# Delta phase: key-token loads get their own semaphore pair, with the start-up loads and the first weight loads reordered

A Trainium2 kernel in raw Bass, reviewed for correctness before it was run.

## The reference

~~~python
import numpy as np
import jax
import jax.numpy as jnp
def _softmax(x, axis=-1):
    return jax.nn.softmax(x, axis=axis)
def _gelu(x):
    return jax.nn.gelu(x, approximate=True)
def _silu(x):
    return jax.nn.silu(x)
def _sigmoid(x):
    return jax.nn.sigmoid(x)
def _layernorm(x, axis=-1, eps=1e-05):
    m = jnp.mean(x, axis=axis, keepdims=True)
    v = jnp.var(x, axis=axis, keepdims=True)
    return (x - m) / jnp.sqrt(v + eps)
def _scatter_add(tgt, idx, src, axis=0):
    return tgt.at[idx].add(src)
def _segment_sum(src, seg, n):
    return jax.ops.segment_sum(src, seg, n)
kernel_name = 'mk_seq_postln_d1_jaxref_r4_667b9b'
def setup_inputs(seed: int=0):
    np.random.seed(seed)
    _w = jnp.asarray
    def _L0_attn_setup():
        import jax, jax.numpy as jnp
        import numpy as np
        from jax.scipy.linalg import solve_triangular
        B, L, D, H = (1, 512, 256, 4)
        DK = DV = D // H
        CONV = 4
        FIR_S, FIR_M, FIR_L = (3, 15, 63)
        CHUNK = 32
        def _l2norm(x):
            return x * jax.lax.rsqrt(jnp.sum(x * x, -1, keepdims=True) + 1e-06)
        def _short_conv(x, w):
            K = w.shape[-1]
            l = x.shape[1]
            xp = jnp.pad(x, ((0, 0), (K - 1, 0), (0, 0)))
            y = sum((xp[:, j:j + l, :] * w[:, j] for j in range(K)))
            return jax.nn.silu(y)
        def _fir(x, filt):
            b, l, h, d = x.shape
            K = filt.shape[-1]
            xf = jnp.transpose(x.reshape(b, l, h * d), (0, 2, 1))
            y = jax.lax.conv_general_dilated(xf, filt.reshape(h * d, 1, K), (1,), [(K - 1, 0)], feature_group_count=h * d)
            return jnp.transpose(y, (0, 2, 1)).reshape(b, l, h, d)
        def _delta_rule_chunkwise(q, k, v, beta):
            b, h, Lq, dk = q.shape
            c = CHUNK
            n = Lq // c
            q = _l2norm(q)
            k = _l2norm(k)
            v = v * beta[..., None]
            kb = k * beta[..., None]
            rs = lambda t: t.reshape(b, h, n, c, t.shape[-1])
            qc, kc, vc, kbc = (rs(q), rs(k), rs(v), rs(kb))
            tri_strict = jnp.tril(jnp.ones((c, c), bool), -1)
            A = jnp.where(tri_strict, -(kbc @ jnp.swapaxes(kc, -1, -2)), 0.0)
            eye = jnp.eye(c, dtype=q.dtype)
            M = eye - A
            T = solve_triangular(M, jnp.broadcast_to(eye, M.shape), lower=True)
            u = T @ vc
            w = T @ kbc
            causal = jnp.tril(jnp.ones((c, c), bool))
            def step(S, inp):
                q_i, k_i, u_i, w_i = inp
                attn = jnp.where(causal, q_i @ jnp.swapaxes(k_i, -1, -2), 0.0)
                u_adj = u_i - w_i @ S
                o_i = q_i @ S + attn @ u_adj
                return (S + jnp.swapaxes(k_i, -1, -2) @ u_adj, o_i)
            S0 = jnp.zeros((b, h, dk, v.shape[-1]), q.dtype)
            mv = lambda t: jnp.moveaxis(t, 2, 0)
            _, o = jax.lax.scan(step, S0, (mv(qc), mv(kc), mv(u), mv(w)))
            return jnp.moveaxis(o, 0, 2).reshape(b, h, Lq, -1)
        def _rmsnorm(x, w, eps=1e-05):
            return x * jax.lax.rsqrt(jnp.mean(x * x, -1, keepdims=True) + eps) * w
        key = jax.random.key(seed)
        ks = jax.random.split(key, 16)
        wn = lambda k, shape, s: jax.random.normal(k, shape, jnp.float32) * s
        def fir_init(k, K):
            f = jnp.zeros((H, DV, K), jnp.float32).at[..., -1].set(1.0)
            return f + wn(k, (H, DV, K), 0.01)
        return {'hidden_states': jax.random.normal(ks[0], (B, L, D), jnp.float32), 'Wq': wn(ks[1], (D, D), 0.02), 'Wk': wn(ks[2], (D, D), 0.02), 'Wv': wn(ks[3], (D, D), 0.02), 'Wb': wn(ks[4], (H, D), 0.02), 'conv_q': wn(ks[5], (D, CONV), 0.1), 'conv_k': wn(ks[6], (D, CONV), 0.1), 'conv_v': wn(ks[7], (D, CONV), 0.1), 'fir_s': fir_init(ks[8], FIR_S), 'fir_m': fir_init(ks[9], FIR_M), 'fir_l': fir_init(ks[10], FIR_L), 'gate_w': wn(ks[11], (H, 5, D), 1.0 / np.sqrt(D)), 'gate_b': jnp.zeros((H, 5), jnp.float32), 'log_temp': jnp.zeros((H, 1), jnp.float32), 'eps_param': jnp.full((H, 1), 0.02, jnp.float32), 'norm_w': jnp.ones((DV,), jnp.float32), 'Wo': wn(ks[12], (D, D), 0.02)}
    _L0_attn_in = _L0_attn_setup()
    def _L0_ffn_setup():
        import jax, jax.numpy as jnp
        import numpy as np
        D_IN, D_HID = (256, 1024)
        def _ternary(key, shape):
            return jax.random.randint(key, shape, -1, 2).astype(jnp.float32)
        def _tlin(x, w, s):
            return jnp.einsum('bsi,oi->bso', x, w) * s
        key = jax.random.key(seed)
        ks = jax.random.split(key, 12)
        inv = lambda fan: 1.0 / np.sqrt(fan).astype(np.float32)
        return {'x': jax.random.normal(ks[0], (4, 512, D_IN), dtype=jnp.float32), 'w1_w': _ternary(ks[1], (D_HID, D_IN)), 'w1_s': jax.random.uniform(ks[2], (D_HID,), dtype=jnp.float32) * inv(D_IN), 'w2_w': _ternary(ks[3], (D_HID, D_IN)), 'w2_s': jax.random.uniform(ks[4], (D_HID,), dtype=jnp.float32) * inv(D_IN), 'h1_w': _ternary(ks[5], (D_HID, D_HID)), 'h1_s': jax.random.uniform(ks[6], (D_HID,), dtype=jnp.float32) * inv(D_HID), 'h2_w': _ternary(ks[7], (D_HID, D_HID)), 'h2_s': jax.random.uniform(ks[8], (D_HID,), dtype=jnp.float32) * inv(D_HID), 'w3_w': _ternary(ks[9], (D_IN, D_HID)), 'w3_s': jax.random.uniform(ks[10], (D_IN,), dtype=jnp.float32) * inv(D_HID)}
    _L0_ffn_in = _L0_ffn_setup()
    _d = {'L0_attn_hidden_states': _L0_attn_in['hidden_states'], 'L0_attn_Wq': _L0_attn_in['Wq'], 'L0_attn_Wk': _L0_attn_in['Wk'], 'L0_attn_Wv': _L0_attn_in['Wv'], 'L0_attn_Wb': _L0_attn_in['Wb'], 'L0_attn_conv_q': _L0_attn_in['conv_q'], 'L0_attn_conv_k': _L0_attn_in['conv_k'], 'L0_attn_conv_v': _L0_attn_in['conv_v'], 'L0_attn_fir_s': _L0_attn_in['fir_s'], 'L0_attn_fir_m': _L0_attn_in['fir_m'], 'L0_attn_fir_l': _L0_attn_in['fir_l'], 'L0_attn_gate_w': _L0_attn_in['gate_w'], 'L0_attn_gate_b': _L0_attn_in['gate_b'], 'L0_attn_log_temp': _L0_attn_in['log_temp'], 'L0_attn_eps_param': _L0_attn_in['eps_param'], 'L0_attn_norm_w': _L0_attn_in['norm_w'], 'L0_attn_Wo': _L0_attn_in['Wo'], 'L0_ffn_w1_w': _L0_ffn_in['w1_w'], 'L0_ffn_w1_s': _L0_ffn_in['w1_s'], 'L0_ffn_w2_w': _L0_ffn_in['w2_w'], 'L0_ffn_w2_s': _L0_ffn_in['w2_s'], 'L0_ffn_h1_w': _L0_ffn_in['h1_w'], 'L0_ffn_h1_s': _L0_ffn_in['h1_s'], 'L0_ffn_h2_w': _L0_ffn_in['h2_w'], 'L0_ffn_h2_s': _L0_ffn_in['h2_s'], 'L0_ffn_w3_w': _L0_ffn_in['w3_w'], 'L0_ffn_w3_s': _L0_ffn_in['w3_s']}
    _x0 = _d['L0_attn_hidden_states']
    _d['L0_attn_hidden_states'] = jax.random.normal(jax.random.fold_in(jax.random.key(seed), 1), (4, 2048, 256), dtype=_x0.dtype)
    del _x0
    return _d
def reference(L0_attn_hidden_states, L0_attn_Wq, L0_attn_Wk, L0_attn_Wv, L0_attn_Wb, L0_attn_conv_q, L0_attn_conv_k, L0_attn_conv_v, L0_attn_fir_s, L0_attn_fir_m, L0_attn_fir_l, L0_attn_gate_w, L0_attn_gate_b, L0_attn_log_temp, L0_attn_eps_param, L0_attn_norm_w, L0_attn_Wo, L0_ffn_w1_w, L0_ffn_w1_s, L0_ffn_w2_w, L0_ffn_w2_s, L0_ffn_h1_w, L0_ffn_h1_s, L0_ffn_h2_w, L0_ffn_h2_s, L0_ffn_w3_w, L0_ffn_w3_s):
    def _L0_attn_ref(hidden_states, Wq, Wk, Wv, Wb, conv_q, conv_k, conv_v, fir_s, fir_m, fir_l, gate_w, gate_b, log_temp, eps_param, norm_w, Wo):
        import jax, jax.numpy as jnp
        import numpy as np
        from jax.scipy.linalg import solve_triangular
        B, L, D, H = (1, 512, 256, 4)
        DK = DV = D // H
        CONV = 4
        FIR_S, FIR_M, FIR_L = (3, 15, 63)
        CHUNK = 32
        def _l2norm(x):
            return x * jax.lax.rsqrt(jnp.sum(x * x, -1, keepdims=True) + 1e-06)
        def _short_conv(x, w):
            K = w.shape[-1]
            l = x.shape[1]
            xp = jnp.pad(x, ((0, 0), (K - 1, 0), (0, 0)))
            y = sum((xp[:, j:j + l, :] * w[:, j] for j in range(K)))
            return jax.nn.silu(y)
        def _fir(x, filt):
            b, l, h, d = x.shape
            K = filt.shape[-1]
            xf = jnp.transpose(x.reshape(b, l, h * d), (0, 2, 1))
            y = jax.lax.conv_general_dilated(xf, filt.reshape(h * d, 1, K), (1,), [(K - 1, 0)], feature_group_count=h * d)
            return jnp.transpose(y, (0, 2, 1)).reshape(b, l, h, d)
        def _delta_rule_chunkwise(q, k, v, beta):
            b, h, Lq, dk = q.shape
            c = CHUNK
            n = Lq // c
            q = _l2norm(q)
            k = _l2norm(k)
            v = v * beta[..., None]
            kb = k * beta[..., None]
            rs = lambda t: t.reshape(b, h, n, c, t.shape[-1])
            qc, kc, vc, kbc = (rs(q), rs(k), rs(v), rs(kb))
            tri_strict = jnp.tril(jnp.ones((c, c), bool), -1)
            A = jnp.where(tri_strict, -(kbc @ jnp.swapaxes(kc, -1, -2)), 0.0)
            eye = jnp.eye(c, dtype=q.dtype)
            M = eye - A
            T = solve_triangular(M, jnp.broadcast_to(eye, M.shape), lower=True)
            u = T @ vc
            w = T @ kbc
            causal = jnp.tril(jnp.ones((c, c), bool))
            def step(S, inp):
                q_i, k_i, u_i, w_i = inp
                attn = jnp.where(causal, q_i @ jnp.swapaxes(k_i, -1, -2), 0.0)
                u_adj = u_i - w_i @ S
                o_i = q_i @ S + attn @ u_adj
                return (S + jnp.swapaxes(k_i, -1, -2) @ u_adj, o_i)
            S0 = jnp.zeros((b, h, dk, v.shape[-1]), q.dtype)
            mv = lambda t: jnp.moveaxis(t, 2, 0)
            _, o = jax.lax.scan(step, S0, (mv(qc), mv(kc), mv(u), mv(w)))
            return jnp.moveaxis(o, 0, 2).reshape(b, h, Lq, -1)
        def _rmsnorm(x, w, eps=1e-05):
            return x * jax.lax.rsqrt(jnp.mean(x * x, -1, keepdims=True) + eps) * w
        b, l, d = hidden_states.shape
        q = _short_conv(hidden_states @ Wq.T, conv_q).reshape(b, l, H, DK)
        k = _short_conv(hidden_states @ Wk.T, conv_k).reshape(b, l, H, DK)
        v_direct = _short_conv(hidden_states @ Wv.T, conv_v).reshape(b, l, H, DV)
        beta = jax.nn.sigmoid(hidden_states @ Wb.T)
        tp = lambda t: jnp.transpose(t, (0, 2, 1, 3))
        delta_out = tp(_delta_rule_chunkwise(tp(q), tp(k), tp(v_direct), jnp.transpose(beta, (0, 2, 1))))
        local_s = _fir(v_direct, fir_s)
        local_m = _fir(v_direct, fir_m)
        local_l = _fir(v_direct, fir_l)
        logits = jnp.einsum('bld,hpd->blhp', hidden_states, gate_w) + gate_b
        temp = jnp.exp(log_temp).reshape(1, 1, H, 1)
        probs = jax.nn.softmax(logits / temp, -1)
        eps = jnp.clip(eps_param, 0.0, 0.2).reshape(1, 1, H, 1)
        probs = probs * (1.0 - 5.0 * eps) + eps
        o = probs[..., 0:1] * local_s + probs[..., 1:2] * local_m + probs[..., 2:3] * local_l + probs[..., 3:4] * delta_out + probs[..., 4:5] * v_direct
        o = _rmsnorm(o, norm_w)
        return o.reshape(b, l, H * DV) @ Wo.T
    def _L0_ffn_ref(x, w1_w, w1_s, w2_w, w2_s, h1_w, h1_s, h2_w, h2_s, w3_w, w3_s):
        import jax, jax.numpy as jnp
        import numpy as np
        D_IN, D_HID = (256, 1024)
        def _ternary(key, shape):
            return jax.random.randint(key, shape, -1, 2).astype(jnp.float32)
        def _tlin(x, w, s):
            return jnp.einsum('bsi,oi->bso', x, w) * s
        h = jax.nn.silu(_tlin(x, w1_w, w1_s)) * _tlin(x, w2_w, w2_s)
        h = jax.nn.gelu(_tlin(h, h1_w, h1_s), approximate=False)
        h = jax.nn.gelu(_tlin(h, h2_w, h2_s), approximate=False)
        return _tlin(h, w3_w, w3_s)
    x = L0_attn_hidden_states
    x = _layernorm(x + _L0_attn_ref(x, L0_attn_Wq, L0_attn_Wk, L0_attn_Wv, L0_attn_Wb, L0_attn_conv_q, L0_attn_conv_k, L0_attn_conv_v, L0_attn_fir_s, L0_attn_fir_m, L0_attn_fir_l, L0_attn_gate_w, L0_attn_gate_b, L0_attn_log_temp, L0_attn_eps_param, L0_attn_norm_w, L0_attn_Wo), axis=-1)
    x = _layernorm(x + _L0_ffn_ref(x, L0_ffn_w1_w, L0_ffn_w1_s, L0_ffn_w2_w, L0_ffn_w2_s, L0_ffn_h1_w, L0_ffn_h1_s, L0_ffn_h2_w, L0_ffn_h2_s, L0_ffn_w3_w, L0_ffn_w3_s), axis=-1)
    return x
_drawn_inputs = setup_inputs
def setup_inputs(seed=0):
    import zlib
    import numpy as np
    out = dict(_drawn_inputs(seed))
    spreads = {'L0_attn_gate_b': (0.0, 0.721),
     'L0_attn_log_temp': (0.0, 0.8),
     'L0_attn_eps_param': (0.019999999552965164, 0.6),
     'L0_attn_norm_w': (1.0, 0.2)}
    factors = {'L0_attn_Wb': 4.478,
     'L0_ffn_w1_w': 8.0,
     'L0_ffn_w1_s': 8.0,
     'L0_ffn_w2_w': 8.0,
     'L0_ffn_w2_s': 8.0,
     'L0_ffn_h1_w': 8.0,
     'L0_ffn_h1_s': 8.0,
     'L0_ffn_h2_w': 8.0,
     'L0_ffn_h2_s': 8.0,
     'L0_ffn_w3_w': 8.0,
     'L0_ffn_w3_s': 8.0}
    for name, (base, spread) in spreads.items():
        noise = np.random.default_rng([zlib.crc32(name.encode()), seed]).standard_normal(out[name].shape)
        drawn = base * np.exp(spread * noise) if base else spread * noise
        out[name] = jnp.asarray(drawn.astype(out[name].dtype))
    for name, factor in factors.items():
        out[name] = (out[name] * factor).astype(out[name].dtype)
    return out
~~~

## The kernel before

This version passed the check below.

Parts that the change does not touch are left out, as marked.

~~~python
import concourse.bass as bass
from concourse import mybir
from contextlib import ExitStack
f32 = mybir.dt.float32
f32r = mybir.dt.float32r
i32 = mybir.dt.int32
ALU = mybir.AluOpType
ACT = mybir.ActivationFunctionType
AX = mybir.AxisListType
P = 128
BATCH, SEQ, D, HEADS = 4, 2048, 256, 4
DK = D // HEADS
KT = D // P
STEPS = SEQ // P
TOK = BATCH * P
CONV = 4
HALO = CONV - 1
XW = P + HALO
FIRS = (3, 15, 63)
NF = len(FIRS)
WIN = 64
FIRPAD = 3 * WIN
FCH = 4
TCH = 8
NTOE = 3
SHORT = (64 + 1 - FIRS[1]) // 16 * 16
CH = 32
NQ = P // CH
BH = BATCH * KT
NS = 2 * BH
GRP = STEPS * NS
SLOTS = GRP * NQ // P
PARTS = 4
PART_STEPS = STEPS // PARTS
PSLOTS = SLOTS // PARTS
PGRP = GRP // PARTS
EARLY = 2
EARLY_COLS = {7: (0, 1, 8), 8: (0, 8, 14), 9: (0, 14, 20), 10: (0, 20, 31),
              11: (1, 1, 8), 12: (1, 8, 14), 13: (1, 14, 20), 14: (1, 20, 26), 15: (1, 26, 31)}
HID = 1024
HT = HID // P
NGATE = HEADS * 5
NRAW = NGATE + HEADS + HEADS
LN_EPS = 1e-5
L2_EPS = 1e-6
C_ID, C_ATT, C_SEL, C_END = 0, P, P + P // 2, P + P // 2 + 2
HALVES = (slice(0, P // 2), slice(P // 2, P))
W1, W2, H1, H2, W3 = 0, KT * HID, 2 * KT * HID, 2 * KT * HID + HT * HID, 2 * KT * HID + 2 * HT * HID
W_END = W3 + HT * D
HC = 2 * CH
GB = BATCH // 2
GK = GB * KT
GS = 2 * GK
GROUPS = 2 * STEPS
RING = 4
WCH = W_END // GROUPS
class Stage:
    def __init__(self, nc, sems):
        self.nc, self.ctx, self.sems = nc, ExitStack(), sems
    def sb(self, name, shape, dt=f32):
        return self.ctx.enter_context(self.nc.sbuf_tensor(name, shape, dt))
    def ps(self, name, shape):
        return self.ctx.enter_context(self.nc.psum_tensor(name, shape, f32))
    def sem(self, name):
        return self.sems.enter_context(self.nc.semaphore(name))
    def pair(self, name):
        return [self.sem(f"{name}{i}") for i in range(2)]
def row(ap, t):
# ... lines 69 to 113 left out
FIRST = (slice(0, CH), slice(HC, HC + CH))
SECOND = (slice(CH, HC), slice(HC + CH, P))
# ... lines 116 to 124 left out
def project(nc, sems, io, keep):
    st = Stage(nc, sems)
    with st.ctx:
# ... lines 128 to 138 left out
        NE = PART_STEPS * BATCH
# ... lines 140 to 143 left out
        NT = STEPS * BATCH
# ... lines 145 to 155 left out
        zero_stored = st.sem("p1_zero_stored")
        xt_ready = st.pair("p1_xt_ready")
        proj_ready, tap_done = st.sem("p1_proj_ready"), st.sem("p1_tap_done")
        conv_step, conv_done, silu_done = st.sem("p1_conv_step"), st.sem("p1_conv_done"), st.sem("p1_silu_done")
        sq_done, sqk_done, kk_summed = st.sem("p1_sq_done"), st.sem("p1_sqk_done"), st.sem("p1_kk_summed")
        kk_stored = st.pair("p1_kk_stored")
        exp0_done, gam0_link, gam0_done, gam0_turned, gam0_out = (
            st.sem(f"p1_{n}") for n in ("exp0_done", "gam0_link", "gam0_done", "gam0_turned", "gam0_out"))
        kk_ready, ktok_ready, vtok_ready, small_ready = (st.sem(f"p1_{n}_ready") for n in ("kk", "ktok", "vtok", "small"))
        kk_out, ktok_out, vtok_out, small_out = (st.sem(f"p1_{n}_out") for n in ("kk", "ktok", "vtok", "small"))
        qk_stored, k_stored, v_stored = (st.pair(f"p1_{n}_stored") for n in ("qk", "k", "v"))
        NL = 4
        CB = 3 * KT
        with nc.Block() as block:
# ... lines 170 to 286 left out
            def _(act):
# ... lines 288 to 324 left out
                def step(t, p, n, follow, fresh):
                    for cb in range(CB):
# ... lines 327 to 339 left out
                        if cb >= 1:
                            if cb == 1 and not fresh:
                                act.wait_ge(qk_stored[p], (n + 1 - p) * 16)
                                act.wait_ge(sq_done, t - 1)
# ... lines 344 to 490 left out
SUB_LINKS = 2 + 2 * (CH - 2)
# ... lines 492 to 538 left out
def weights_fir(nc, sems, io, keep):
    st = Stage(nc, sems)
    with st.ctx:
        LATE = PARTS - EARLY
# ... lines 543 to 560 left out
        NT = STEPS * BATCH
        NG = DK // FCH
        NGRP = HEADS * NG
        PER_TOE = TCH // FCH
        NWIN = 3 * BATCH
        gam_ps = gam_bank[:, 0:LATE * HC]
        pw_ps = pw_bank[:, 0:HEADS * NF * WIN]
        OPS = 2 * (CH - 2)
        SUB_FIRST, SUB_END = 4, 4 + OPS * 13 // 15
        D_OUT, T_OUT = {2: 0, 6: 1, 29: 2, 30: 3}, {4: 0, 8: 1}
        GROUP_IN = 14
        TURNS = {2: (0,), 5: (1,), 28: (2, 3)}
        LATER = slice(EARLY * PART_STEPS * BATCH, STEPS * BATCH)
# ... lines 574 to 589 left out
        inv_stored, turned = st.sem("p2_inv_stored"), st.sem("p2_turned")
        turned_stored = st.pair("p2_turned_stored")
        tables_turned, tables_out = st.sem("p2_tables_turned"), st.sem("p2_tables_out")
        win_in = st.pair("p2_win_in")
        conv_ready, weighed, two_done = st.sem("p2_conv_ready"), st.sem("p2_weighed"), st.sem("p2_two_done")
        mixed_done, mixed_stored = st.sem("p2_mixed_done"), st.pair("p2_mixed_stored")
        columns_scaled, above_zero = st.sem("p2_columns_scaled"), st.sem("p2_above_zero")
        with nc.Block() as block:
            @block.sync
            def _(sp):
# ... lines 600 to 612 left out
                for n in range(HEADS * DK // TCH):
# ... lines 614 to 626 left out
                    if n == GROUP_IN:
                        sp.wait_ge(keep["lt0_zero"], 1)
                        sp.wait_ge(inv_stored, 64)
                        sp.wait_ge(turned_stored[0], 64)
                        matrices_in(sp, io, keep["qk0"], keep["lt0"], keep["tt0"], 0, 0, keep["prep_in"][0])
                store(HEADS - 1)
                sp.wait_ge(keep["prep_in"][0], 16 * 5)
                sp.wait_ge(inv_stored, 32 * PARTS)
                for u in range(2):
# ... lines 636 to 763 left out
def delta(nc, sems, io, keep):
    st = Stage(nc, sems)
    with st.ctx:
# ... lines 767 to 777 left out
        att = [st.sb(f"att{i}", [P, GS, HC]) for i in range(RING)]
        tt = [keep["tt0"], *(st.sb(f"tt{i}", [P, GS, HC]) for i in range(1, RING))]
        lt = [keep["lt0"], st.sb("lt1", [P, GS, HC])]
        nmat = [st.sb(f"nmat{i}", [P, GS, HC]) for i in range(2)]
        v2 = [st.sb(f"v2{i}", [P, GB, HEADS, DK]) for i in range(2)]
        x0 = st.sb("x0", [P, GK, 2, DK])
        us = st.sb("us", [P, GK, 2, DK])
        S = st.sb("S", [P, 2, GK, 2, DK])
        o = [st.sb(f"o{i}", [P, GK, 2, DK]) for i in range(2)]
        osq = st.sb("osq", [P, GS, DK])
        ss = st.sb("ss", [P, GS])
        oT = st.sb("oT", [P, 2, GK, P])
        wraw = [st.sb(f"wraw{i}", [P, WCH]) for i in range(2)]
        wr = keep["wr"]
        worst = st.sb("worst", [P, GROUPS])
        total = st.sb("total", [P, 1])
        ones = st.sb("ones", [P, 1])
        flag = st.sb("flag", [1, 1])
        XY = st.ps("XY", [P, GK, 2, DK])
        XO = st.ps("XO", [P, GK, 2, DK])
        SI = st.ps("SI", [P, 2, 512])
        Q = st.ps("Q", [P, 2, 512])
        NA = st.ps("NA", [P, 2, GS, CH])
        TW = st.ps("TW", [P, 512])
        state = SI[:, :, 0:GK * DK].rearrange("p e (k d) -> p e k d", d=DK)
        scores = Q[:, :, 0:GK * HC]
        turned = TW[:, :].rearrange("p (k n) -> p k n", n=P)
        proj = TW[:, :].rearrange("p (b d) -> p b d", d=D)
        const, scales = keep["const"], keep["scales"]
        ident = const[:, C_ID:C_ID + P]
        power_set, par_in, wo_done, ready, tables_done = (
            st.sem(f"p3_{n}") for n in ("power_set", "par_in", "wo_done", "ready", "tables_done"))
        prep_in = keep["prep_in"]
        slots = [st.pair(f"p3_slots{n}_in") for n in range(2)]
        fs_ready, q_ready, n_ready, a_ready, y_ready, s_ready, o_ready, t_ready, w_ready = (
            st.sem(f"p3_{n}_ready") for n in ("fs", "q", "n", "a", "y", "s", "o", "t", "w"))
        x_done, att_done, state_done, o_done, mixed, ss_done, on_done = (
            st.sem(f"p3_{n}") for n in ("x_done", "att_done", "state_done", "o_done", "mixed", "ss_done", "on_done"))
        y_out, w_compared = st.sem("p3_y_out"), st.sem("p3_w_compared")
        n_out, u_done, t_out, a_out, sq_done, w_rounded = (
            st.sem(f"p3_{n}") for n in ("n_out", "u_done", "t_out", "a_out", "sq_done", "w_rounded"))
        v2_done, direct_done, prep_done, rs_done, pool_link = (
            st.sem(f"p3_{n}") for n in ("v2_done", "direct_done", "prep_done", "rs_done", "pool_link"))
        y_stored, wraw_in = (st.pair(f"p3_{n}") for n in ("y_stored", "wraw_in"))
        total_summed, total_ready, flag_done, flag_stored = (
            st.sem(f"p3_{n}") for n in ("total_summed", "total_ready", "flag_done", "flag_stored"))
        NPREP = 6
        LAST = GROUPS
        def rows_of(u):
            return slice(0, HC) if u == 0 else slice(HC, P) if u == LAST else slice(0, P)
        with nc.Block() as block:
            @block.sync
            def _(sp):
                def group_in(v, r, n):
                    p, e = r % 2, r % 2
                    matrices_in(sp, io, qk[r], lt[p], tt[r], n, e, prep_in[p])
                    keys_in(r, n)
                def keys_in(r, n):
                    e = r % 2
                    sp.dma_start(ktok[r][:, :, :], io["k_s"][bass.ds(n, 1), :, e * GB:(e + 1) * GB, :].rearrange("o p b d -> p (o b) d")
                                 ).then_inc(prep_in[e], 16)
                def slots_in(part, t):
                    rows, u = slice(part * HC, part * HC + HC), 2 * t + part
                    for first, end in ((0, GB), (GB, BATCH)) if u % RING == RING - 1 else ((0, BATCH),):
                        r = (u + first // GB) % RING
                        places = slice(r, r + (end - first) // GB)
                        sp.dma_start(vtok[rows, :, places, :, :].rearrange("p h r b d -> p h (r b d)"),
                                     io["v_s"][:, rows, t + 1, first:end, :].rearrange("h p b d -> p h (b d)")).then_inc(slots[part][t % 2], 16)
                        sp.dma_start(mix[rows, places, :, :, :].rearrange("p r b h d -> p (r b h) d"),
                                     io["mix_s"][part, t, first:end, :, :, :].rearrange("b h m d -> m (b h) d")).then_inc(slots[part][t % 2], 16)
                def store(v, r, n):
                    e = r % 2
                    sp.wait_ge(y_out, v + 4)
                    sp.dma_start(io["y_s"][bass.ds(n, 1), :, e * GB:(e + 1) * GB, :].rearrange("o p b d -> p (o b) d"), y[r % 2][:, :, :]
                                 ).then_inc(y_stored[r % 2], 16)
                def step(u, r, n):
                    sp.wait_ge(s_ready, u + 1)
                    if u + 3 < GROUPS:
                        group_in(u + 3, (r + 3) % RING, n + 2 if r % 2 else n + 1)
                    if u >= 3:
                        store(u - 3, (r + 1) % RING, n - 1 if r % 2 else n - 2)
                    sp.wait_ge(mixed, u + 1)
                    t = n + 2 if u % 2 else n + 1
                    if t < STEPS:
                        slots_in(1 - u % 2, t)
                slots_in(0, 0)
                keys_in(0, 0)
                sp.wait_ge(ready, 2)
                group_in(1, 1, 0)
                slots_in(1, 0)
                slots_in(0, 1)
                sp.dma_start(wo_raw[:, :, :], io["w_o"]).then_inc(par_in, 16)
                sp.dma_start(norm_w[:, :], io["norm_w"]).then_inc(par_in, 16)
                sp.wait_ge(n_ready, 1)
                group_in(2, 2, 1)
                for u in range(GROUPS):
                    step(u, u % RING, u // 2)
                for p in range(2):
                    sp.wait_ge(y_stored[p], 48)
                sp.dma_start(keep["x1"][:, :, :], row(io["y_s"], 0)).then_inc(keep["x1_in"][0], 16)
                sp.dma_start(keep["xres"][:, :, :], io["x"][:, 0:P, :].rearrange("b p d -> p b d")).then_inc(keep["xres_in"], 16)
                sp.dma_start(keep["scol"][:, :], io["scol"]).then_inc(keep["par_in"], 16)
                src = io["srow"]
                sp.dma_start(keep["srow"][:, :], bass.AP(tensor=src.tensor, offset=0, ap=[[0, P], [1, D]])).then_inc(keep["par_in"], 16)
                for v in range(GROUPS - 3, GROUPS):
                    store(v, v % RING, v // 2)
                sp.wait_ge(flag_done, 1)
                sp.dma_start(io["flag_s"], flag[:, :]).then_inc(flag_stored, 16)
                for p in range(2):
                    sp.wait_ge(y_stored[p], 8 * GROUPS + 32)
                sp.wait_ge(flag_stored, 16)
            @block.tensor
            def _(pe):
                def chunks(u, r):
                    new, old = (r, 0, slice(0, HC)), ((r - 1) % RING, 1, slice(HC, P))
                    return [new] if u == 0 else [old] if u == LAST else [new, old]
                def tokens(k, half):
                    return slice(k // KT * P + half * HC, k // KT * P + half * HC + HC)
                def from_state(u, r):
                    pe.wait_ge(state_done, u)
                    pe.wait_ge(u_done, u)
                    for k in range(GK):
                        for g, half, rows in chunks(u, r):
                            last = nc.tensor.matmul(XY[rows, k, :, :], qk[g][:, KT + k % KT, tokens(k, half)], S[:, g % 2, k, :, :],
                                                    start=True, stop=True)
                    last.then_inc(fs_ready, 1)
                def queries_keys(v, r, n):
                    if v:
                        pe.wait_ge(prep_in[r % 2], n * (16 * NPREP) + 16 * NPREP)
                    pe.wait_ge(att_done, v)
                    for k in range(GK):
# ... lines 909 to 914 left out
                    last.then_inc(q_ready, 1)
                def first_round(v, r):
                    pe.wait_ge(a_out, v)
                    for c in range(GS):
                        for rows in HALVES:
                            last = nc.tensor.matmul(NA[rows, 0, c, :], lt[r % 2][rows, c, :], tt[r][rows, c, CH:HC],
                                                    start=True, stop=True)
                    last.then_inc(n_ready, 1)
                def second_round(v, r):
                    pe.wait_ge(n_out, v + 1)
                    for c in range(GS):
                        for rows in HALVES:
                            last = nc.tensor.matmul(NA[rows, 1, c, :], nmat[r % 2][rows, c, :], tt[r][rows, c, CH:HC],
                                                    start=True, stop=True)
                    last.then_inc(a_ready, 1)
                def solve(u, r):
                    pe.wait_ge(x_done, u + 1)
                    if u != LAST:
                        pe.wait_ge(a_out, u + 1)
                    for k in range(GK):
                        for par in range(2):
                            for g, half, rows in chunks(u, r):
                                last = nc.tensor.matmul(XY[rows, k, par, :], tt[g][rows, par * GK + k, :], x0[rows, k, par, :],
                                                        start=True, stop=True)
                    last.then_inc(y_ready, 1)
                def queries_state(u, r):
                    pe.wait_ge(o_done, u)
                    for k in range(GK):
                        for g, half, rows in chunks(u, r):
                            nc.tensor.matmul(XO[rows, k, :, :], qk[g][:, k % KT, tokens(k, half)], S[:, g % 2, k, :, :],
                                             start=(k == 0), stop=False)
                def new_state(u, r, n):
                    if u == 0:
                        pe.wait_ge(prep_in[0], 16 * NPREP)
                    pe.wait_ge(u_done, u + 1)
                    for k in range(GK):
                        for par in range(2):
                            c = k % KT * P + par * DK
                            for g, half, rows in chunks(u, r):
                                last = nc.tensor.matmul(state[64 * par:64 * par + DK, g % 2, k, :], ktok[g][rows, k // KT, c:c + DK],
                                                        us[rows, k, par, :], start=True, stop=True)
                    last.then_inc(s_ready, 1)
                def queries_solution(u, r):
                    if u == LAST:
                        pe.wait_ge(u_done, u + 1)
                    if u != LAST:
                        pe.wait_ge(att_done, u + 1)
                    for k in range(GK):
                        for par in range(2):
                            for g, half, rows in chunks(u, r):
                                last = nc.tensor.matmul(XO[rows, k, par, :], att[g][rows, par * GK + k, :], us[rows, k, par, :],
                                                        start=False, stop=(k == GK - 1 and par == 1))
                    last.then_inc(o_ready, 1)
                def turn(u, r):
                    pe.wait_ge(on_done, u + 1)
                    pe.wait_ge(y_out, u + 2)
                    for k in range(GK):
                        last = nc.tensor.transpose(turned[:, k, :], o[r % 2][:, k, :, :].rearrange("p r d -> p (r d)"), ident)
                    last.then_inc(t_ready, 1)
                def project_out(v, r):
                    pe.wait_ge(t_out, v + 2)
                    for b in range(GB):
                        for hh in range(KT):
                            last = nc.tensor.matmul(proj[:, b, :], oT[:, r % 2, b * KT + hh, :], wo[:, hh, :],
                                                    start=(hh == 0), stop=(hh == KT - 1))
                    last.then_inc(w_ready, 1)
                def step(u, r, n):
# ... lines 982 to 988 left out
                    if u >= 1:
                        turn(u - 1, (r - 1) % RING)
                    if u < LAST:
                        new_state(u, r, n)
                    queries_solution(u, r)
# ... lines 994 to 1000 left out
                pe.wait_ge(ready, 3)
                for u in range(LAST + 1):
                    if u == 2:
                        pe.wait_ge(wo_done, 1)
                    step(u, u % RING, u // 2)
                turn(LAST, LAST % RING)
                project_out(GROUPS - 1, (GROUPS - 1) % RING)
                pe.wait_ge(total_summed, 1)
                pe.wait_ge(u_done, LAST + 1)
                nc.tensor.matmul(XY[0:1, 0, 0, 0:1], total[:, :], ones[:, :], start=True, stop=True).then_inc(total_ready, 1)
            @block.scalar
            def _(act):
                def first_out(v, r):
                    act.wait_ge(n_ready, v + 1)
                    for rows in SECOND:
                        last = nc.scalar.activation(nmat[r % 2][rows, :, 0:CH], NA[rows, 0, :, :], ACT.Copy)
# ... lines 1017 to 1026 left out
                def turned_out(u, r):
                    act.wait_ge(t_ready, u + 1)
                    if u != LAST:
                        last = nc.scalar.activation(oT[:, r % 2, :, 0:HC], turned[:, :, 0:HC], ACT.Copy)
                    if not (u == 0):
                        last = nc.scalar.activation(oT[:, (r - 1) % 2, :, HC:P], turned[:, :, HC:P], ACT.Copy)
                    last.then_inc(t_out, 1)
# ... lines 1034 to 1047 left out
                    nc.scalar.activation(wr[:, c * WCH:c * WCH + WCH], wraw[r % 2][:, :], ACT.Copy).then_inc(w_rounded, 1)
                def step(u, r, n):
                    prep = u + 1 < GROUPS
                    if u >= 3:
                        projected_out(u - 3, (r + 1) % RING, n - 1 if r % 2 else n - 2)
                    if prep:
                        first_out(u + 1, (r + 1) % RING)
                    solution(u, r)
                    if u >= 1:
                        turned_out(u - 1, (r - 1) % RING)
                    if prep:
                        second_out(u + 1, (r + 1) % RING)
                    squares(u, r)
                    if u < GROUPS:
                        round_weights(u, r, n)
                    if 1 <= u < GROUPS - 1:
                        act.wait_ge(w_compared, u)
                        raw_weights(u + 1, (r + 1) % RING)
                sources = [scales[:, n, :, :].rearrange("p t (e s) -> p (t e) s", e=2) for n in range(2)]
                for n in range(3):
                    for rows, first in ((slice(0, HC), 0), (slice(HC, P), 1)):
                        if n < 2:
                            last = nc.scalar.activation(tables[rows, n, first:first + GROUPS, :], sources[n][rows, :, :], ACT.Copy)
                        else:
                            for b in range(GB):
                                last = nc.scalar.activation(
                                    tables[rows, n, first:first + GROUPS, b * HEADS:b * HEADS + HEADS],
                                    keep["pw"][rows, :, 4, :].rearrange("p h (v b) -> p b v h", b=GB)[:, b, :, :], ACT.Copy)
                last.then_inc(tables_done, 1)
                act.wait_ge(ready, 2)
                first_out(0, 0)
                second_out(0, 0)
                raw_weights(0, 0)
                raw_weights(1, 1)
                for u in range(LAST + 1):
                    step(u, u % RING, u // 2)
                projected_out(LAST - 2, (LAST - 2) % RING, (LAST - 2) // 2)
                turned_out(LAST, LAST % RING)
                projected_out(LAST - 1, (LAST - 1) % RING, (LAST - 1) // 2)
                act.wait_ge(total_ready, 1)
                nc.scalar.activation(flag[:, :], XY[0:1, 0, 0, 0:1], ACT.Copy).then_inc(flag_done, 1)
            @block.vector
            def _(dve):
                def right_side(u, r):
                    rows = rows_of(u)
                    dve.wait_ge(v2_done, u + 1)
                    dve.wait_ge(fs_ready, u + 1)
                    nc.vector.tensor_tensor(x0[rows, :, :, :].rearrange("p k r d -> p (k r) d"),
                                            v2[r % 2][rows, :, :, :].rearrange("p b h d -> p (b h) d"),
                                            XY[rows, :, :, :].rearrange("p k r d -> p (k r) d"), ALU.subtract).then_inc(x_done, 1)
                def head_norm(u, r):
                    rows = rows_of(u)
                    dve.wait_ge(rs_done, u + 1)
                    of = o[r % 2][rows, :, :, :].rearrange("p k r d -> p (k r) d")
                    nc.vector.scalar_tensor_tensor(out=of, in0=of, scalar=float(DK) ** 0.5, in1=bcast(ss[rows, :], DK),
                                                   op0=ALU.mult, op1=ALU.mult).then_inc(on_done, 1)
                def causal(v, r):
                    dve.wait_ge(q_ready, v + 1)
                    nc.vector.tensor_tensor(att[r][:, :, :].rearrange("p (r k) n -> p r k n", r=2),
                                            scores.rearrange("p r (k n) -> p r k n", n=HC), att_mask, ALU.mult).then_inc(att_done, 1)
                def state_out(u):
                    dve.wait_ge(s_ready, u + 1)
                    e = slice(0, 1) if u == 0 else slice(0, 2)
                    for par in range(2):
                        rows = slice(64 * par, 64 * par + DK)
# ... lines 1113 to 1133 left out
                def step(u, r, n):
                    if u <= LAST:
                        right_side(u, r)
                    if 1 <= u <= LAST + 1:
                        head_norm(u - 1, (r - 1) % RING)
                    if u + 1 < GROUPS:
                        causal(u + 1, (r + 1) % RING)
                    if u < LAST:
                        state_out(u)
                    if u <= LAST:
                        outputs(u, r)
                    if 1 <= u <= GROUPS:
                        compare_weights(u - 1, (r - 1) % RING)
                    if u <= LAST:
                        head_sums(u)
                def zeros(buf):
# ... lines 1150 to 1164 left out
                dve.wait_ge(tables_done, 1)
                for u in range(LAST + 2):
                    step(u, u % RING, u // 2)
                    if u == 1:
                        dve.wait_ge(par_in, 32)
                        nc.vector.tensor_scalar(wo[:, :, :], wo_raw[:, :, :], norm_w[:, 0:1], None, ALU.mult).then_inc(wo_done, 1)
                    if u == LAST:
                        dve.wait_ge(w_compared, GROUPS)
                        nc.vector.tensor_reduce(total[:, :], worst[:, :], AX.X, ALU.add).then_inc(total_summed, 1)
# ... lines 1174 to 1190 left out
            def _(pool):
# ... lines 1192 to 1197 left out
                def prep(u, r, n):
                    rows = rows_of(u)
                    if u == LAST:
                        pool.wait_ge(rs_done, u - 1)
                    if u < LAST:
                        pool.wait_ge(slots[0][n % 2], n // 2 * 32 + 32)
                    if u:
# ... lines 1205 to 1211 left out
                    nc.gpsimd.tensor_tensor(mix[rows, r, :, :, :], mix[rows, r, :, :, :], v, ALU.add).then_inc(prep_done, 1)
                    if u in (0, LAST):
                        pool.wait_ge(prep_done, u + 1)
                def norm(u):
# ... lines 1216 to 1219 left out
                def step(u, r, n):
                    if u + 1 <= LAST:
                        pool.wait_ge(x_done, u)
                        prep(u + 1, (r + 1) % RING, n + 1 if r % 2 else n)
                    norm(u)
                prep(0, 0, 0)
                for u in range(LAST + 1):
                    step(u, u % RING, u // 2)
                mv1, rstd1 = keep["mv1"], keep["rstd1"]
# ... lines 1229 to 1232 left out
def ffn(nc, sems, io, keep):
    outer = Stage(nc, sems)
    with outer.ctx:
# ... lines 1236 to 1245 left out
        B = [outer.ps(f"B{i}", [P, TOK]) for i in range(4)]
        O = outer.ps("O", [P, BATCH, D])
        T = outer.ps("T", [P, KT, TOK])
# ... lines 1249 to 1261 left out
        par_in, power_set = keep["par_in"], outer.sem("p5_power_set")
        x_in, out_stored, w_in = keep["x1_in"], outer.pair("p5_out_stored"), outer.pair("p5_w_in")
        (tr_ready, xh_done, x_split, bank_ready, gate_done, f_ready, hi_done, lo_done, o_ready, o_free, z_done,
         st_done, var_done, rs_link, rstd_done, out_done, blk_used) = (outer.sem(f"p5_{n}") for n in (
# ... lines 1266 to 1269 left out
        BLOCKS = 3 * HT
        F0 = 4
        SLOTS_T = 4 * HT
        WBLOCKS = 3 * HT + KT
# ... lines 1274 to 1279 left out
        with nc.Block() as block:
# ... lines 1281 to 1321 left out
            def _(pe):
# ... lines 1323 to 1366 left out
                def last_layer(t, general):
# ... lines 1368 to 1379 left out
                    else:
                        for first in range(2):
                            for k in range(HT):
                                if first == 0:
                                    pe.wait_ge(lo_done, t * BLOCKS + 2 * HT + k + 1)
                                for i in range(2):
                                    for b in (first, first + 2):
                                        last = nc.tensor.matmul(O[:, b, :], sets[0][i][:, k, b * P:b * P + P],
                                                                wr[:, W3 + k * D:W3 + k * D + D], start=(k == 0 and i == 0),
                                                                stop=(k == HT - 1 and i == 1))
                    last.then_inc(o_ready, 1) if not general else pe.drain().then_inc(o_ready, 1)
                def two_tiles(i, general):
                    for p in range(2):
# ... lines 1393 to 1410 left out
            def _(act):
# ... lines 1412 to 1418 left out
                def layers(t, general):
                    for m in range(HT):
                        act.wait_ge(bank_ready, t * SLOTS_T + 2 * m + 1)
                        act.wait_ge(f_ready, F0 + t * BLOCKS + (m - 1 if m >= 2 else 2 * m - 2))
                        nc.scalar.activation(gate[m % 2][:, :], B[2 * m % 4][:, :], ACT.Silu, scale=scol[:, m:m + 1]).then_inc(gate_done, 1)
                        if not general and m:
                            high(t, m - 1)
                    if not general:
                        high(t, HT - 1)
                    for layer in (1, 2):
                        for m in range(HT):
                            slot = (layer + 1) * HT + m
                            n = layer * HT + m
                            act.wait_ge(bank_ready, t * SLOTS_T + slot + 1)
                            if not general:
                                act.wait_ge(lo_done, t * BLOCKS + n - 2)
                            dst = full[layer % 2][:, m, :] if general else yb[n % 3][:, :]
                            last = nc.scalar.activation(dst, B[slot % 4][:, :], ACT.Gelu, scale=scol[:, slot:slot + 1])
                            if not general:
                                last = nc.scalar.activation(sets[layer % 2][0][:, m, :], B[slot % 4][:, :], ACT.Gelu,
                                                            scale=scol[:, slot:slot + 1])
# ... lines 1440 to 1448 left out
            def _(dve):
# ... lines 1450 to 1465 left out
                def layers(t, general, after_first, after_second):
                    for m in range(HT):
                        dve.wait_ge(gate_done, t * HT + m + 1)
                        dve.wait_ge(bank_ready, t * SLOTS_T + 2 * m + 2)
                        if not general and m >= 3:
                            dve.wait_ge(lo_done, t * BLOCKS + m - 2)
                        dst = full[0][:, m, :] if general else yb[m % 3][:, :]
                        nc.vector.scalar_tensor_tensor(out=dst, in0=B[(2 * m + 1) % 4][:, :], scalar=scol[:, HT + m:HT + m + 1],
                                                       in1=gate[m % 2][:, :], op0=ALU.mult, op1=ALU.mult).then_inc(f_ready, 1)
                        if not general and m:
                            low(t, m - 1, 0, m - 1)
                    if not general:
                        low(t, HT - 1, 0, HT - 1)
                    for layer in (1, 2):
                        for m in range(HT):
                            if not general:
                                low(t, layer * HT + m, layer % 2, m)
                            if layer == 1 and m < len(after_first):
                                after_first[m]()
                            if layer == 2 and m < len(after_second):
                                after_second[m]()
                    if not general:
                        dve.wait_ge(lo_done, t * BLOCKS + BLOCKS)
                def norm1(t, p, n):
# ... lines 1490 to 1537 left out
                def emit(general):
                    if not general:
                        split(0)
                    layers(0, general, [], norm1(1, 1, 0))
                    if not general:
                        split(1)
                    with dve.Fori(0, STEPS // 2 - 1) as i:
                        for p in range(2):
                            t = i * 2 + p + 1
                            layers(t, general, tail(t - 1, p, i), norm1(t + 1, p, i + 1))
                            if not general:
                                split(t + 1)
                    layers(STEPS - 1, general, tail(STEPS - 2, 0, STEPS // 2 - 1), [])
# ... lines 1551 to 1578 left out
def build(nc, io):
    sems = ExitStack()
    with sems:
        whole = Stage(nc, sems)
        with whole.ctx:
# ... lines 1584 to 1588 left out
            keep["qk0"], keep["lt0"], keep["tt0"] = (whole.sb("qk0", [P, 2 * KT, GB * P]), whole.sb("lt0", [P, GS, HC]),
                                                     whole.sb("tt0", [P, GS, HC]))
            keep["prep_in"], keep["lt0_zero"] = whole.pair("p3_prep_in"), whole.sem("lt0_zero")
            early = Stage(nc, sems)
            with early.ctx:
# ... lines 1594 to 1596 left out
                keep["tri"] = early.sb("tri", [P, SLOTS, CH, CH])
                keep["tri_in"], keep["inv_done"] = early.pair("tri_in"), early.pair("inv_done")
                keep["gamT"], keep["neg_gamT"] = early.sb("gamT", [P, SLOTS, CH]), early.sb("neg_gamT", [P, SLOTS, CH])
                keep["outer0"] = early.sb("outer0", [P, PSLOTS * (CH // 2) * (CH // 2)])
# ... lines 1601 to 1608 left out
            with late.ctx:
# ... lines 1610 to 1614 left out
                keep["scol"], keep["srow"] = late.sb("scol", [P, 4 * HT]), late.sb("srow", [P, D])
                keep["x1_in"], keep["par_in"] = late.pair("p5_x_in"), late.sem("p5_par_in")
                for n in ("xres_in", "x1_sum", "st1_done", "var1_done", "rs1_link", "rstd1_done", "x1_ready"):
                    keep[n] = late.sem(f"p5_{n}")
# ... lines 1619 to 1649 left out
SCRATCH = {
# ... lines 1651 to 1660 left out
def kernel(**inputs):
# ... lines 1662 to 1666 left out
    io = {k[3:]: nc.dram_tensor(k, v.shape, f32, kind="ExternalInput").ap() for k, v in arrays.items()}
    for k, shape in SCRATCH.items():
        io[k] = nc.dram_tensor(k, shape, f32).ap()
    io["out"] = nc.dram_tensor("out", (BATCH, SEQ, D), f32, kind="ExternalOutput").ap()
# ... lines 1671 to 1674 left out
~~~

## The change

The key tokens `ktok` are needed only by `new_state`, later in a step than the matrices that `queries_keys` needs. The change counts them on a separate pair `kt_in`, so that `prep_in` covers only the five matrix loads and the score matmuls no longer wait for keys. At start-up it puts group 1's matrices ahead of the keys and issues group 2's loads before `slots_in(0, 1)` and the output weights. It also holds the first raw FFN weight loads back until the first state product has run, so that they do not compete for the DMA engines.

~~~diff
--- before.py
+++ after.py
@@ -806,9 +806,9 @@
         const, scales = keep["const"], keep["scales"]
         ident = const[:, C_ID:C_ID + P]
         power_set, par_in, wo_done, ready, tables_done = (
             st.sem(f"p3_{n}") for n in ("power_set", "par_in", "wo_done", "ready", "tables_done"))
-        prep_in = keep["prep_in"]
+        prep_in, kt_in = keep["prep_in"], st.pair("p3_kt_in")
         slots = [st.pair(f"p3_slots{n}_in") for n in range(2)]
         fs_ready, q_ready, n_ready, a_ready, y_ready, s_ready, o_ready, t_ready, w_ready = (
             st.sem(f"p3_{n}_ready") for n in ("fs", "q", "n", "a", "y", "s", "o", "t", "w"))
         x_done, att_done, state_done, o_done, mixed, ss_done, on_done = (
@@ -820,9 +820,9 @@
             st.sem(f"p3_{n}") for n in ("v2_done", "direct_done", "prep_done", "rs_done", "pool_link"))
         y_stored, wraw_in = (st.pair(f"p3_{n}") for n in ("y_stored", "wraw_in"))
         total_summed, total_ready, flag_done, flag_stored = (
             st.sem(f"p3_{n}") for n in ("total_summed", "total_ready", "flag_done", "flag_stored"))
-        NPREP = 6
+        NPREP = 5
         LAST = GROUPS
         def rows_of(u):
             return slice(0, HC) if u == 0 else slice(HC, P) if u == LAST else slice(0, P)
         with nc.Block() as block:
@@ -830,13 +830,14 @@
             def _(sp):
                 def group_in(v, r, n):
                     p, e = r % 2, r % 2
                     matrices_in(sp, io, qk[r], lt[p], tt[r], n, e, prep_in[p])
-                    keys_in(r, n)
+                    if not (n == 0):
+                        keys_in(r, n)
                 def keys_in(r, n):
                     e = r % 2
                     sp.dma_start(ktok[r][:, :, :], io["k_s"][bass.ds(n, 1), :, e * GB:(e + 1) * GB, :].rearrange("o p b d -> p (o b) d")
-                                 ).then_inc(prep_in[e], 16)
+                                 ).then_inc(kt_in[e], 16)
                 def slots_in(part, t):
                     rows, u = slice(part * HC, part * HC + HC), 2 * t + part
                     for first, end in ((0, GB), (GB, BATCH)) if u % RING == RING - 1 else ((0, BATCH),):
                         r = (u + first // GB) % RING
@@ -860,17 +861,18 @@
                     t = n + 2 if u % 2 else n + 1
                     if t < STEPS:
                         slots_in(1 - u % 2, t)
                 slots_in(0, 0)
-                keys_in(0, 0)
                 sp.wait_ge(ready, 2)
                 group_in(1, 1, 0)
+                keys_in(0, 0)
                 slots_in(1, 0)
+                sp.wait_ge(n_ready, 1)
+                group_in(2, 2, 1)
+                keys_in(1, 0)
                 slots_in(0, 1)
                 sp.dma_start(wo_raw[:, :, :], io["w_o"]).then_inc(par_in, 16)
                 sp.dma_start(norm_w[:, :], io["norm_w"]).then_inc(par_in, 16)
-                sp.wait_ge(n_ready, 1)
-                group_in(2, 2, 1)
                 for u in range(GROUPS):
                     step(u, u % RING, u // 2)
                 for p in range(2):
                     sp.wait_ge(y_stored[p], 48)
@@ -943,10 +945,10 @@
                         for g, half, rows in chunks(u, r):
                             nc.tensor.matmul(XO[rows, k, :, :], qk[g][:, k % KT, tokens(k, half)], S[:, g % 2, k, :, :],
                                              start=(k == 0), stop=False)
                 def new_state(u, r, n):
-                    if u == 0:
-                        pe.wait_ge(prep_in[0], 16 * NPREP)
+                    if u != LAST:
+                        pe.wait_ge(kt_in[r % 2], n * 16 + 16)
                     pe.wait_ge(u_done, u + 1)
                     for k in range(GK):
                         for par in range(2):
                             c = k % KT * P + par * DK
@@ -1076,8 +1078,9 @@
                 last.then_inc(tables_done, 1)
                 act.wait_ge(ready, 2)
                 first_out(0, 0)
                 second_out(0, 0)
+                act.wait_ge(fs_ready, 1)
                 raw_weights(0, 0)
                 raw_weights(1, 1)
                 for u in range(LAST + 1):
                     step(u, u % RING, u // 2)
~~~

## The check

The check is the build for the chip, then a run in the instruction-level simulator with its race detector on. The run must end, and the outputs must be finite and agree with the reference within bounds. The ways it can end:

A. it passes
B. a data race: two accesses to the same memory (SBUF, PSUM or DRAM) that nothing orders, a PSUM bank conflict among them
C. a semaphore race: a wait that different increments can meet, or an increment or clear that is not ordered with a wait and can change what the wait sees
D. deadlock or hang: instructions wait on each other for ever, whether the build finds the cycle, the simulator stops, or the run times out
E. NaN or inf turns up in an output or on the way
F. wrong values: finite, but they differ from the reference by more than the check allows
G. a read of memory that was never written or still holds another tile's data, or an access out of bounds
H. the build refuses the kernel: no space, an operand or instruction that the hardware rules do not allow, or a check of the builder such as low-precision accumulation
I. the chip stops the program with an error

## The review, before the run

**Least trusted: `kt_in`, two loads in flight on one semaphore.** Keys of group v increment `kt_in[v % 2]`, and `new_state(v)` waits for `n * 16 + 16`. SP issues group u+3 after `sp.wait_ge(s_ready, u + 1)`, which follows `new_state(u)`. At that point PE has waited for the keys of group u, but not for those of u+1, and u+1 shares its semaphore with u+3.

The start has the same shape. `keys_in(0, 0)` and the keys inside `group_in(2, 2, 1)` both go to `kt_in[0]`, separated only by `n_ready >= 1`, which does not depend on keys. PE's wait for 16 could in principle be filled by group 2's partial increments. The Trainium skill's DMA page warns of this and advises one semaphore per in-flight slot. `slots`, split by part and by `t % 2`, follows that advice; `kt_in` would need four entries.

Whether the detector objects is the question, and the old code gives evidence. There `keys_in(0,0)` raised `prep_in[0]` from 80 to 96, and `group_in(2,2,1)` added 96 more on the same semaphore after only the waits `ready >= 2` and `n_ready >= 1`. PE waited for `16 * NPREP` = 96 in `new_state(0)`. That overlap too is all on the SP queue, and it passed. This points to a detector that treats one queue's increments as ordered. All increments of each `kt_in` semaphore come from SP in group order, so each threshold then names one load. The evidence is a single start-up case; the new overlap recurs at every step, and the start-up loads now sit closer together.

**`prep_in` counts.** `matrices_in` makes five increments of 16. Group 0's 80 come from the FIR phase, where SP waits for `16 * 5`. Group v then reaches `n*80+80` on its parity, matching `n * (16 * NPREP) + 16 * NPREP` with `NPREP = 5`. No key load is left on this pair. Group u+3 shares a semaphore and `lt` with u+1; the visible code fits `queries_keys(u+1)` and `first_round(u+1)` preceding `new_state(u)`, as the unchanged `lt` reuse already requires.

**`kt_in` counts.** Group 0 takes `kt_in[0]` to 16, group 1 takes `kt_in[1]` to 16, group 2 takes `kt_in[0]` to 32, group 3 takes `kt_in[1]` to 32. `if not (n == 0)` skips only the call for group 1, and `keys_in(1, 0)` supplies that load. Each of the 32 groups is loaded once and waited for once.

**`ktok` reuse.** Group u+3 overwrites slot (u-1) % 4, last read as the old chunk in `new_state(u)`, before `s_ready` reaches u+1. The old chunk's load was waited for one step earlier on PE. No other visible reader uses `ktok`. Safe.

**SP start-up.** `n_ready` 1 needs group 0's matrices, loaded in the earlier phase. It needs neither `slots_in(0, 1)`, `wo_raw` nor `norm_w`, which now follow it. `par_in` is first needed after Vector's step 1, `wo_done` at PE step 2, and slots for t = 1 at pool `prep(2)`. No cycle.

**ScalarE's new wait.** `act.wait_ge(fs_ready, 1)` comes after `first_out(0, 0)` and `second_out(0, 0)`, so PE's first rounds can finish. `from_state(0)` waits for `state_done` and `u_done` at 0. The first rounded weights are consumed later, by `compare_weights(0)` in Vector's step 1. A deadlock would need PE to place `second_round(1)` before `from_state(0)`. PE's `step` does not do that: `from_state(u, r)` comes first in it.

**The rest.** Shapes, dtypes, arithmetic and PSUM use are unchanged. Two more semaphores join a list held for the whole build; some declarations are not shown. The end of the program leaves no key load unwaited.

Chances: A 0.62, B 0.04, C 0.25, D 0.04, E 0.005, F 0.015, G 0.01, H 0.015, I 0.005.

Forecast: A

## The result

The version failed with a semaphore race.

~~~text
SemaphoreRace: PE (I-6839) waits for semaphore $187 p3_kt_in0 >= 16, which can be met by SP (I-6326) (incremented it to 16) and also by SP (I-6335) (incremented it to 32): on hardware the wait may pass after either.
~~~

## The repair

A later version passed the same check. Against the failing version:

~~~diff
--- before.py
+++ after.py
@@ -801,19 +801,19 @@
         TW = st.ps("TW", [P, 512])
         state = SI[:, :, 0:GK * DK].rearrange("p e (k d) -> p e k d", d=DK)
         scores = Q[:, :, 0:GK * HC]
         turned = TW[:, :].rearrange("p (k n) -> p k n", n=P)
         proj = TW[:, :].rearrange("p (b d) -> p b d", d=D)
         const, scales = keep["const"], keep["scales"]
         ident = const[:, C_ID:C_ID + P]
         power_set, par_in, wo_done, ready, tables_done = (
             st.sem(f"p3_{n}") for n in ("power_set", "par_in", "wo_done", "ready", "tables_done"))
-        prep_in, kt_in = keep["prep_in"], st.pair("p3_kt_in")
+        prep_in, kt_in = keep["prep_in"], [st.sem(f"p3_kt_in{i}") for i in range(RING)]
         slots = [st.pair(f"p3_slots{n}_in") for n in range(2)]
         fs_ready, q_ready, n_ready, a_ready, y_ready, s_ready, o_ready, t_ready, w_ready = (
             st.sem(f"p3_{n}_ready") for n in ("fs", "q", "n", "a", "y", "s", "o", "t", "w"))
         x_done, att_done, state_done, o_done, mixed, ss_done, on_done = (
             st.sem(f"p3_{n}") for n in ("x_done", "att_done", "state_done", "o_done", "mixed", "ss_done", "on_done"))
         y_out, w_compared = st.sem("p3_y_out"), st.sem("p3_w_compared")
         n_out, u_done, t_out, a_out, sq_done, w_rounded = (
             st.sem(f"p3_{n}") for n in ("n_out", "u_done", "t_out", "a_out", "sq_done", "w_rounded"))
         v2_done, direct_done, prep_done, rs_done, pool_link = (
@@ -830,19 +830,19 @@
             def _(sp):
                 def group_in(v, r, n):
                     p, e = r % 2, r % 2
                     matrices_in(sp, io, qk[r], lt[p], tt[r], n, e, prep_in[p])
                     if not (n == 0):
                         keys_in(r, n)
                 def keys_in(r, n):
                     e = r % 2
                     sp.dma_start(ktok[r][:, :, :], io["k_s"][bass.ds(n, 1), :, e * GB:(e + 1) * GB, :].rearrange("o p b d -> p (o b) d")
-                                 ).then_inc(kt_in[e], 16)
+                                 ).then_inc(kt_in[r], 16)
                 def slots_in(part, t):
                     rows, u = slice(part * HC, part * HC + HC), 2 * t + part
                     for first, end in ((0, GB), (GB, BATCH)) if u % RING == RING - 1 else ((0, BATCH),):
                         r = (u + first // GB) % RING
                         places = slice(r, r + (end - first) // GB)
                         sp.dma_start(vtok[rows, :, places, :, :].rearrange("p h r b d -> p h (r b d)"),
                                      io["v_s"][:, rows, t + 1, first:end, :].rearrange("h p b d -> p h (b d)")).then_inc(slots[part][t % 2], 16)
                         sp.dma_start(mix[rows, places, :, :, :].rearrange("p r b h d -> p (r b h) d"),
                                      io["mix_s"][part, t, first:end, :, :, :].rearrange("b h m d -> m (b h) d")).then_inc(slots[part][t % 2], 16)
@@ -941,19 +941,19 @@
                     last.then_inc(y_ready, 1)
                 def queries_state(u, r):
                     pe.wait_ge(o_done, u)
                     for k in range(GK):
                         for g, half, rows in chunks(u, r):
                             nc.tensor.matmul(XO[rows, k, :, :], qk[g][:, k % KT, tokens(k, half)], S[:, g % 2, k, :, :],
                                              start=(k == 0), stop=False)
                 def new_state(u, r, n):
                     if u != LAST:
-                        pe.wait_ge(kt_in[r % 2], n * 16 + 16)
+                        pe.wait_ge(kt_in[r], n // 2 * 16 + 16)
                     pe.wait_ge(u_done, u + 1)
                     for k in range(GK):
                         for par in range(2):
                             c = k % KT * P + par * DK
                             for g, half, rows in chunks(u, r):
                                 last = nc.tensor.matmul(state[64 * par:64 * par + DK, g % 2, k, :], ktok[g][rows, k // KT, c:c + DK],
                                                         us[rows, k, par, :], start=True, stop=True)
                     last.then_inc(s_ready, 1)
                 def queries_solution(u, r):
~~~

## Which parts matter

Each of these was run through the same check:

- only the part of the repair at lines 810 to 810 (from `prep_in, kt_in = keep["prep_in"], st.pair("p3_kt_in")`) of the failing version: failed with a semaphore race, as before
- only the part of the repair at lines 839 to 839 (from `).then_inc(kt_in[e], 16)`) of the failing version: was refused by the build ("IndexError: list index out of range /   line 829, in delta: @block.sync /   line 870, in _: group_in(2, 2, 1)")
- only the part of the repair at lines 950 to 950 (from `pe.wait_ge(kt_in[r % 2], n * 16 + 16)`) of the failing version: was refused by the build ("IndexError: list index out of range /   line 891, in delta: @block.tensor /   line 1007, in _: step(u, u % RING, u // 2)")
- the repair without its part at lines 810 to 810 (from `prep_in, kt_in = keep["prep_in"], st.pair("p3_kt_in")`) of the failing version: was refused by the build ("IndexError: list index out of range /   line 829, in delta: @block.sync /   line 870, in _: group_in(2, 2, 1)")
- the repair without its part at lines 839 to 839 (from `).then_inc(kt_in[e], 16)`) of the failing version: failed with a semaphore race, as before
- the repair without its part at lines 950 to 950 (from `pe.wait_ge(kt_in[r % 2], n * 16 + 16)`) of the failing version: deadlocked ("DeadlockException: Deadlock detected! / simulate(): machine quiescent with 12 timeline(s) still parked — deadlock: /   core 0 I-11158: parked on SemWait { wait: SyncWait { sync_type: semaphore, id: 198, ant_name: Some("p3_a_ready"), wait_mode: sem_ge_imm, wait_value: Some(6), wait_reg: None }, receive_overhead_ns: 8 }")

## Why

**The fault.** Two key loads share one semaphore, and the second can be issued before the wait for the first has passed. `keys_in` ends in `).then_inc(kt_in[e], 16)` with `e = r % 2`, so groups 0 and 2 both count on `kt_in[0]`. PE waits in `new_state` with `pe.wait_ge(kt_in[r % 2], n * 16 + 16)`.

The threshold 16 on `kt_in[0]` belongs to n = 0 and even r, so the reported wait is that of `new_state(0)`. On SP, `keys_in(0, 0)` brings the count to 16 and the keys inside `group_in(2, 2, 1)` bring it to 32. Between them stand two loads of `slots_in(1, 0)`, `sp.wait_ge(n_ready, 1)` and five matrix loads. With one number per instruction the second key load comes nine after the first, which fits I-6326 and I-6335.

The only wait between the two is on `n_ready`, which comes from `first_round` and depends neither on the keys nor on `new_state(0)`. SP first waits for `new_state(0)` at `sp.wait_ge(s_ready, u + 1)` in `step(0)`, after group 2 is issued. So either load's increments can help meet the wait.

The same gap comes again in SP's `step(0)`, with groups 1 and 3 on `kt_in[1]`. SP issues group u+3 after `new_state(u)`, but the keys of group u+1, on the same semaphore, are waited for only in `new_state(u+1)`. Before the change they counted on `prep_in`, which `queries_keys(u+1)` waits for. If that call precedes `new_state(u)` on PE, as the order of Vector's `step` suggests, the old steady state was ordered. Moving the wait later removed that order.

**The repair.** It has three parts: four semaphores, `.then_inc(kt_in[r], 16)`, and `pe.wait_ge(kt_in[r], n // 2 * 16 + 16)`. Groups u and u+4 now share one. Group u+4 is issued in SP's `step(u+1)`, after `s_ready >= u + 2`, hence after PE has passed the wait of `new_state(u)`. Each semaphore receives 8 loads, 128 in all, and the last wait (u = 31, n = 15) asks for 7 * 16 + 16 = 128. This is a cure: no second load is in flight on a semaphore still being waited for.

**The parts.** All three are needed. Four semaphores alone, or the repair without the new increment, give the race again. Using `kt_in[r]` with only a pair runs out of the list.

Without the new wait line it deadlocks. On PE `new_state(4)` comes before `new_state(5)`, and asks `kt_in[0]` for 48. The third increment there is group 8's, in SP's `step(5)`, behind `s_ready >= 6`, which `new_state(5)` gives. A timeline parked on `p3_a_ready` at 6 fits PE stuck in step 4, before the second round of group 5.

**Kept.** `NPREP = 5`, `keys_in(1, 0)` and `act.wait_ge(fs_ready, 1)` stay in the passing version. The start-up reorder stays too.

**Not settled.** In the old start-up, `keys_in(0, 0)` and group 2 also shared `prep_in[0]` with only the waits on `ready` and `n_ready` between them, and that version passed. Nothing shown says why. Group 2 then came after `slots_in(0, 1)` and two parameter loads.

## On a chip

It could do harm on a chip. The Trainium skill's DMA page says a load runs on up to 16 engines that finish independently and each raise the semaphore, and that with two loads in flight on one semaphore a wait can pass on the later one's early completions, as observed on trn2. `new_state(0)` could then read `ktok[0]` before all its keys have landed, giving a wrong state without an error; no chip run is shown.

## The review in hindsight

The review named the cause in its first two paragraphs, down to `kt_in`, the start-up pair and the four-entry remedy, yet chose A and gave C 0.25. The step that went wrong is "This points to a detector that treats one queue's increments as ordered." It rested on one old start-up case whose pass could have other causes. The review itself noted that the start-up loads "now sit closer together".

The code offered a better comparison. The review accepted that `queries_keys(u+1)` precedes `new_state(u)`. With that order, the old steady state waited for all six loads of group u+1 before SP could issue group u+3. Nothing orders the new wait in `new_state(u+1)` before that issue. So the old pass said nothing about overlap in every trip, and the skill's rule of one semaphore per slot, which the review cited, applied directly.

The counts for `prep_in`, and the absence of a deadlock from the new ScalarE wait, hold in the passing version, which keeps both. The message confirms the first two counts on `kt_in[0]`, 16 and 32; no run shown carried the pair's later counts to the end.

## What to carry to other kernels

When a load moves to its own semaphore and is waited for later, ask again whether the next load on that semaphore can be issued before the wait for the previous one has passed. Issue from one queue in order does not make their completions ordered. Count how many loads are in flight at once and, unless the wait takes their total, give each its own semaphore, with allocation, increment and threshold changed together. A pass of a similar overlap in an earlier version does not prove that the checker accepts it.
